# A change to a kernel

A Trainium2 kernel in raw Bass. Each change is traced through the code before it is run; then its result is given, and at the end why.

## The inputs

From the reference program:

~~~python
kernel_name = 'mk_pixart_resid_d4_seqx_r8_c10e00'
~~~

The reference program's inputs, by name, type and shape:

~~~text
x: float32 [64, 64, 128]
ctx_1024: float32 [64, 64, 128]
condB_tau: float32 [64]
fside_BxS2_0: float32 [64, 64]
condB_pt: float32 [64]
_lenS2: int32 [64]
L0_xcond_Wq: float32 [128, 128]
L0_xcond_bq: float32 [128]
L0_xcond_Wk: float32 [128, 128]
L0_xcond_bk: float32 [128]
L0_xcond_Wv: float32 [128, 128]
L0_xcond_bv: float32 [128]
L0_xcond_Wo: float32 [128, 128]
L0_xcond_bo: float32 [128]
L0_ffn_g_info: float32 [12, 2, 128]
L0_ffn_W_qkv: float32 [128, 384]
L0_ffn_W_proj: float32 [128, 128]
L0_ffn_b_proj: float32 [128]
L1_xcond_Wq: float32 [128, 128]
L1_xcond_bq: float32 [128]
L1_xcond_Wk: float32 [128, 128]
L1_xcond_bk: float32 [128]
L1_xcond_Wv: float32 [128, 128]
L1_xcond_bv: float32 [128]
L1_xcond_Wo: float32 [128, 128]
L1_xcond_bo: float32 [128]
L1_ffn_Wg: float32 [128, 8]
L1_ffn_We: float32 [128, 128]
L1_ffn_be: float32 [128]
L2_xcond_W_a: float32 [128, 128]
L2_xcond_W_c: float32 [128, 256]
L2_ffn_gate_w: float32 [128, 8]
L2_ffn_sh_gate: float32 [128, 256]
L2_ffn_sh_up: float32 [128, 256]
L2_ffn_sh_down: float32 [256, 128]
L2_ffn_rt_gate: float32 [8, 128, 256]
L2_ffn_rt_up: float32 [8, 128, 256]
L2_ffn_rt_down: float32 [8, 256, 128]
L3_xcond_Wq: float32 [128, 128]
L3_xcond_bq: float32 [128]
L3_xcond_Wk: float32 [128, 128]
L3_xcond_bk: float32 [128]
L3_xcond_Wv: float32 [128, 128]
L3_xcond_bv: float32 [128]
L3_xcond_Wo: float32 [128, 128]
L3_xcond_bo: float32 [128]
L3_ffn_Wr: float32 [8, 128]
L3_ffn_br: float32 [8]
L3_ffn_W1: float32 [8, 512, 128]
L3_ffn_b1: float32 [8, 512]
L3_ffn_W2: float32 [8, 128, 512]
L3_ffn_b2: float32 [8, 128]
~~~

## The kernel

This version passes the check below. Parts that the changes do not touch are left out, as marked.

~~~python
from contextlib import ExitStack
import numpy as np
import concourse.bass as bass
from concourse import mybir
from concourse.alu_op_type import AluOpType as ALU
ACT = mybir.ActivationFunctionType
AX = mybir.AxisListType
F32 = mybir.dt.float32
BF16 = mybir.dt.bfloat16
I32 = mybir.dt.int32
U32 = mybir.dt.uint32
B, S, D = 64, 64, 128
H, E = 16, 8
G = H // 2
TOK = B * S
TILES = TOK // 128
CHUNK = 512
CHUNKS = TOK // CHUNK
# ... lines 19 to 32 left out
CST = [("ident", 128), ("v_mask", 16), ("add_left", 128), ("head4", HPR), ("heads_pad", 48),
# ... lines 34 to 36 left out
       ("idx_col", 1), ("half_f", 128), ("slot_no", SLOTS), ("row_no", TILES), ("spare_row", SLOTS)]
# ... lines 38 to 42 left out
def constants():
# ... lines 44 to 47 left out
    parts = {
# ... lines 49 to 56 left out
        "not_first": np.tile(np.arange(TILES) > 0, NE)[None, :] + 0 * p[:, None],
# ... lines 58 to 65 left out
        "row_no": 128 * (SLOTS + np.arange(TILES))[None, :] + p[:, None],
# ... lines 67 to 69 left out
def wait_reuse(eng, semaphore, value):
    if not isinstance(value, int) or value > 0:
        eng.wait_ge(semaphore, value)
def pipeline(eng, count, period, lag, step):
    first = -(-max(lag + 1, period) // period)
    for k in range(first * period):
        step(k, k // period, k % period, lambda l, k=k: k - l >= 0)
    with eng.Fori(first, count // period) as turn:
        for u in range(period):
            step(turn * period + u, turn, u, lambda l: True)
    for k in range(count, count + lag):
        step(k, k // period, k % period, lambda l, k=k: k - l < count)
def unrolled(count, lag, step):
    for k in range(count + lag):
        step(k, k // 2, k % 2, lambda l, k=k: 0 <= k - l < count)
def build(nc, a, out):
    ctx = ExitStack()
    with ctx:
# ... lines 88 to 93 left out
        X = sb("X", [128, TILES, D])
        ctxT = sb("ctxT", [128, TOK])
        QT = sb("QT", [128, TILES * (D + 2)])
        ROW = [D + 2, D + 1]
        rows_of_x = [QT[:, 0:TILES * w].rearrange("p (t d) -> p t d", d=w) for w in ROW]
        KT = sb("KT", [128, TOK])
# ... lines 100 to 133 left out
        stats = sb("stats", [128, TILES, 6])
        lnw = sb("lnw", [128, 6, TILES])
        rstd = sb("rstd", [128, TILES])
        nmr = sb("nmr", [128, TILES])
# ... lines 138 to 141 left out
        tau_s = sb("tau_s", [128, B])
# ... lines 143 to 151 left out
        rt = sb("rt", [128, 4, NE, TILES])
# ... lines 153 to 158 left out
        logit = sb("logit", [128, NE, TILES])
        oh = sb("oh", [128, NE, TILES])
# ... lines 161 to 173 left out
        gate = sb("gate", [128, 4, TILES])
# ... lines 175 to 185 left out
        gcols = sb("gcols", [128, 2, TILES])
# ... lines 187 to 189 left out
        e_logit = kbd[0][:, 0:NE * TILES].rearrange("p (e t) -> p e t", e=NE)
        rw = sb("rw", [128, 2, NE])
        rb = sb("rb", [128, NE])
        dest = sb("dest", [128, TILES], U32)
# ... lines 194 to 212 left out
        XS_ROWS = NE * TOK + (SLOTS - TILES) * 128
# ... lines 214 to 238 left out
        stats_ready = sem("stats_ready")
        ln_step = sem("ln_step")
        rsqrt_ready = sem("rsqrt_ready")
        root_inverted = sem("root_inverted")
        norm_ready = sem("norm_ready")
# ... lines 244 to 248 left out
        k_proj = sem("k_proj")
        v_proj = sem("v_proj")
        ctx_first = sem("ctx_first")
        q_ready = sem("q_ready")
        k_ready = sem("k_ready")
# ... lines 254 to 370 left out
        CHAIN_STEPS = 7
# ... lines 372 to 407 left out
        def _(sp):
# ... lines 409 to 430 left out
            for h in range(2):
                sp.dma_start(gcols[64 * h:64 * h + 64, 0, :], a["pt2"][h:h + 1, :].broadcast_to([64, TILES])).then_inc(l2_loaded, 16)
# ... lines 433 to 467 left out
            def mixture(m):
# ... lines 469 to 501 left out
                sp.wait_ge(scattered, 16 * TILES * (m + 1))
# ... lines 503 to 520 left out
            for q in range(4):
                sp.wait_ge(x_updated, TILES * 7 + 8 * q + 8)
# ... lines 523 to 525 left out
        def _(pool):
# ... lines 527 to 532 left out
            for i in range(2):
                rows = slice(64 * i, 64 * i + 64)
# ... lines 535 to 567 left out
            def pause():
                nonlocal pauses
# ... lines 570 to 572 left out
            def scatter(m, q, first, last):
                at, n = GROUP_TILES[m][q]
                ts = slice(at, at + n)
                if first == 0:
# ... lines 577 to 579 left out
                    else:
                        pool.tensor_copy(rows_of_x[1][:, ts, D], row_no[:, ts]).then_inc(numbered, 1)
                        pool.wait_ge(numbered, q + 2)
                for t in range(at + first, at + last):
# ... lines 584 to 587 left out
                    if m == 1 and t == TILES - 3:
# ... lines 589 to 603 left out
            def registers():
                def step(k, turn, u, live):
                    s, r = u, (u + 1) % 2
                    if live(0):
                        wait_reuse(pool, reg_scores, k - 1)
                        pool.tensor_tensor(
                            reg_q[s][:, :].rearrange("p (b i q) -> p b i q", b=4, i=HPR),
                            QT[:, k * 4 * S:(k + 1) * 4 * S].rearrange("p (b s) -> p b s", b=4)[:, :, 0:REG]
                            .unsqueeze(2).broadcast_to([128, 4, HPR, REG]),
                            head4.unsqueeze(1).unsqueeze(3).broadcast_to([128, 4, HPR, REG]),
                            ALU.mult).then_inc(reg_staged, 1)
                    if live(1):
                        c = (k - 1) // 2
                        pool.wait_ge(v_ready, CHUNKS + c + 1)
                        pool.wait_ge(v_upper, CHUNKS + c + 1)
                        wait_reuse(pool, reg_pv, k - 2)
                        pool.tensor_copy(sc2[r][:, :].rearrange("p (g i d) -> p g i d", i=2, d=E),
                                         v_groups[:, 4 * G * (k - 1):4 * G * k, :, 0:E]).then_inc(reg_values, 1)
                unrolled(REG_STEPS, 1, step)
# ... lines 623 to 629 left out
            def mixture(m):
                ln, F, tiles, before = MOE[m]
                if m == 0:
                    pool.wait_ge(x_updated, TILES * 4)
# ... lines 634 to 638 left out
                def put_back(k, turn, u, live):
                    if u % 4 == 0:
                        pool.wait_ge(row_nos, before // 4 + 2 * turn + u // 4 + 1)
# ... lines 642 to 645 left out
                pipeline(pool, tiles, 8, 0, put_back)
# ... lines 647 to 649 left out
            for i in range(2):
                rows = slice(64 * i, 64 * i + 64)
# ... lines 652 to 659 left out
        def _(v):
            v.wait_ge(side_loaded, 48)
            v.tensor_scalar(tau_s[:, :], tau_b[:, :], float(E) ** -0.5, None, ALU.mult).then_inc(ln_step, 1)
            v.tensor_scalar(dl[:, 1, :], dl[:, 0, :], float(E) ** -0.5, None, ALU.mult).then_inc(ln_step, 1)
            v.wait_ge(ln_step, 2)
# ... lines 665 to 675 left out
            n_ln = 2
            def windows():
                v.wait_ge(cst_loaded, CST_DMAS * 16)
                v.wait_ge(l2_loaded, 80)
                v.tensor_scalar(winb[:, 2:3], winb[:, 0:1], -WINDOW, 0.0, ALU.add, ALU.max).then_inc(win_step, 1)
                v.tensor_scalar(winb[:, 3:4], winb[:, 0:1], WINDOW, None, ALU.add).then_inc(win_step, 1)
                v.tensor_copy(winb[:, 1:2], leni[:, :]).then_inc(win_step, 1)
                v.wait_ge(win_step, 3)
                v.tensor_tensor(winb[:, 3:4], winb[:, 3:4], winb[:, 1:2], ALU.min).then_inc(win_step, 1)
                v.tensor_scalar(wmask[:, 0, :], idx_row[0:64, :], winb[:, 2:3], -BIG, ALU.is_lt, ALU.mult).then_inc(win_step, 1)
                v.wait_ge(win_step, 5)
                v.tensor_scalar(wmask[:, 1, :], idx_row[0:64, :], winb[:, 3:4], -BIG, ALU.is_gt, ALU.mult).then_inc(win_step, 1)
                v.wait_ge(win_step, 6)
                v.tensor_tensor(wmaskb[:, :], wmask[:, 0, :], wmask[:, 1, :], ALU.min).then_inc(win_step, 1)
                v.tensor_scalar(gcols[:, 1, :], gcols[:, 0, :], idx_col, None, ALU.subtract).then_inc(gcol_step, 1)
                v.wait_ge(gcol_step, 1)
                v.tensor_tensor(gcols[:, 1, :], gcols[:, 1, :], gcols[:, 1, :], ALU.mult).then_inc(gcol_step, 1)
            def guides():
                v.wait_ge(g_loaded, 16)
                v.tensor_scalar(guide_pad, heads_pad, gcol[:, 0:1], None, ALU.mult).then_inc(sim_step, 1)
                v.tensor_tensor(gcol[:, 1:2], gcol[:, 0:1], gcol[:, 0:1], ALU.mult).then_inc(sim_step, 1)
            def tile_stats(ln, t):
                if ln == 0:
                    v.wait_ge(x_loaded, 64)
                else:
# ... lines 701 to 706 stand in the diff
                n = n_ln
                variance(slice(0, TILES), ln_step, n)
                v.wait_ge(rsqrt_ready, l + 1)
                inverse_root(slice(0, TILES), ln_step, n + 5, root_inverted, l + 1, norm_ready, 2 * l + 1)
                n_ln = n + CHAIN_STEPS
            def variance(ts, counter, n):
                me, mo, se, so = stats[:, ts, 1], stats[:, ts, 4], stats[:, ts, 2], stats[:, ts, 5]
                v.tensor_tensor(lnw[:, 0, ts], me, mo, ALU.add).then_inc(counter, 1)
                v.tensor_tensor(lnw[:, 1, ts], me, mo, ALU.subtract).then_inc(counter, 1)
                v.scalar_tensor_tensor(lnw[:, 2, ts], se, EPS * D, so, ALU.add, ALU.add).then_inc(counter, 1)
                v.wait_ge(counter, n + 2)
                v.scalar_tensor_tensor(lnw[:, 1, ts], lnw[:, 1, ts], 0.25, lnw[:, 1, ts], ALU.mult, ALU.mult).then_inc(counter, 1)
                v.wait_ge(counter, n + 4)
                v.scalar_tensor_tensor(lnw[:, 3, ts], lnw[:, 2, ts], 1.0 / D, lnw[:, 1, ts], ALU.mult, ALU.add).then_inc(counter, 1)
            def inverse_root(ts, counter, n, inverted, i, done, j):
                v.reciprocal(lnw[:, 5, ts], lnw[:, 4, ts]).then_inc(inverted, 1)
                v.wait_ge(inverted, i)
                newton(ts, counter, n, done, j)
            def newton(ts, counter, n, done, j):
                y, t = lnw[:, 5, ts], lnw[:, 1, ts]
                v.tensor_tensor(t, y, y, ALU.mult).then_inc(counter, 1)
                v.wait_ge(counter, n + 1)
                v.scalar_tensor_tensor(t, t, -0.5, lnw[:, 3, ts], ALU.mult, ALU.mult).then_inc(counter, 1)
                v.wait_ge(counter, n + 2)
                v.scalar_tensor_tensor(rstd[:, ts], t, 1.5, y, ALU.add, ALU.mult).then_inc(done, 1)
                v.wait_ge(done, j)
                v.scalar_tensor_tensor(nmr[:, ts], lnw[:, 0, ts], -0.5, rstd[:, ts], ALU.mult, ALU.mult).then_inc(done, 1)
            def normalise_half(ln, k, u):
                if ln not in SHARED_LN:
                    return
                wait_reuse(v, xt_in_psum, CHUNKS * ln + k - 1)
                for j in range(TPC // 2, TPC):
                    t = k * TPC + j
                    v.tensor_scalar(xn[u][:, j, :], X[:, bass.ds(t, 1), :].rearrange("p o d -> p (o d)"),
                                    rstd[:, bass.ds(t, 1)], nmr[:, bass.ds(t, 1)], ALU.mult, ALU.add).then_inc(xn_half, 1)
            def take_values(l, c, slot):
                v.wait_ge(v_proj, CHUNKS * l + c + 1)
                v.tensor_copy(v_groups[0:64, bass.ds(c * CHUNKS * G, CHUNKS * G), 0, 0:E],
                              psO[slot][0:64, :].rearrange("p (g d) -> p g d", d=E)).then_inc(v_ready, 1)
            def keys(l):
                v.wait_ge(cst_loaded, CST_DMAS * 16)
                def step(k, turn, u, live):
                    if live(0):
                        take_values(l, k, u)
                    if l == 0 and live(4):
# ... lines 752 to 761 stand in the diff
                        v.tensor_copy(xts[s][:, :], (psT, psY)[s][:, :]).then_inc(xt_ready, 1)
                    if live(2):
                        c = k - 2
                        r = u
                        v.wait_ge(q_proj, CHUNKS * l + c + 1)
                        v.scalar_tensor_tensor(
                            QT[:, bass.ds(c * CHUNK, CHUNK)].rearrange("p (b s) -> p b s", b=BPC),
                            psS[r][:, :].rearrange("p (b s) -> p b s", b=BPC), bqkv[:, l, 0:1],
                            tau[:, bass.ds(c * BPC, BPC)].unsqueeze(2).broadcast_to([128, BPC, S]),
                            ALU.add, ALU.mult).then_inc(q_ready, 1)
                v.wait_ge(w_loaded, W_DMAS * 16)
                v.wait_ge(norm_ready, 2 * ln + 2)
                pipeline(v, CHUNKS, 2, 2, step)
            def attention(l):
                wb = units_before[l]
                masked = l == 1
                def scores(u):
                    n = wb + u
                    sc = ps_sc[:, :].rearrange("p (r g k) -> p r g k", r=RG, k=S)
                    pr = P_s[u % 2].rearrange("p (t r i k) -> p t r i k", t=2, r=RG, k=S)
                    v.wait_ge(scores_ready, n + 1)
                    for t in range(2):
# ... lines 784 to 790 left out
                    for t in range(2):
                        g = slice(HPR * t, HPR * t + HPR)
# ... lines 793 to 813 left out
                def update(u):
# ... lines 815 to 817 left out
                    v.wait_ge(bo_added, TILES * l + t + 2)
# ... lines 819 to 858 left out
            def four_variances(j):
                v.wait_ge(stats_ready, TILES * 7 + 4 * j + 4)
                variance(slice(4 * j, 4 * j + 4), chain_step, CHAIN_STEPS * j)
            def four_norms(j):
                v.wait_ge(group_root, j + 1)
                newton(slice(4 * j, 4 * j + 4), chain_step, CHAIN_STEPS * j + 5, group_norm, 2 * j + 1)
# ... lines 865 to 870 left out
            def best_of(m, q):
# ... lines 872 to 874 left out
                ts = slice(first, first + size)
                by_tile = lambda x: x.rearrange("p e t -> p t e")
                over = lambda j: gate[:, j, ts].unsqueeze(1).broadcast_to([128, NE, size])
# ... lines 878 to 881 left out
                v.tensor_reduce(gate[:, 0, ts], by_tile(lg), AX.X, ALU.max).then_inc(group_step, 1)
# ... lines 883 to 888 left out
                v.tensor_reduce(gate[:, 1, ts], by_tile(eq), AX.X, ALU.max).then_inc(group_step, 1)
# ... lines 890 to 896 left out
            def place(m, q):
                n = GROUP_STEPS * (GROUPS * m + q)
                first, size = GROUP_TILES[m][q]
                ts = slice(first, first + size)
                v.wait_ge(group_step, n + 6)
                v.tensor_reduce(gate[:, 1, ts], part(m, 5, q).rearrange("p e t -> p t e"), AX.X, ALU.add).then_inc(group_step, 1)
                v.wait_ge(group_step, n + 7)
                v.tensor_copy(dest[:, ts], gate[:, 1, ts]).then_inc(placed, 1)
            def last_groups():
                v.wait_ge(group_norm, 16)
                for t in range(30, TILES):
# ... lines 908 to 914 left out
            def dispatch():
                norms(5)
# ... lines 917 to 922 left out
                v.wait_ge(norm_ready, 2 * 5 + 2)
                rows(0)
                rows(1)
                for k in range(2 * GROUPS + 2):
# ... lines 927 to 931 left out
                    elif q >= 0:
                        rank_of(0, q, psO[1][:, 64:128])
                        v.wait_ge(score_act, q + 1)
                        ts = slice(8 * q, 8 * q + 8)
                        v.tensor_scalar(rows_of_x[0][:, ts, D + 1], gate[:, 2, ts], 0.5, 0.5, ALU.mult, ALU.add).then_inc(scored, 1)
# ... lines 937 to 989 left out
            def registers():
                kept = [xts[i][:, 0:8 * REG_ROWS] for i in range(2)]
                def step(k, turn, u, live):
                    s = u
                    if live(0):
                        sc = psS[s][:, 0:4 * S].rearrange("p (b s) -> p b s", b=4)
                        v.wait_ge(reg_scores, k + 1)
                        wait_reuse(v, reg_shifted, k - 1)
                        v.tensor_reduce(mx[s][:, 0:4], sc, AX.X, ALU.max).then_inc(reg_max, 1)
                        wait_reuse(v, reg_exp, k - 1)
                        v.wait_ge(reg_max, k + 1)
                        v.tensor_tensor(reg_s[s].rearrange("p (b s) -> p b s", b=4), sc,
                                        mx[s][:, 0:4].unsqueeze(2).broadcast_to([128, 4, S]),
                                        ALU.subtract).then_inc(reg_shifted, 1)
                    if live(2):
                        v.wait_ge(reg_pv, k - 1)
                        wait_reuse(v, reg_kept, k - 3)
                        by_head = "p (x i q) -> p x i q"
                        v.tensor_tensor(kept[s].rearrange(by_head, i=HPR, q=REG), psO[s][:, 0:8 * REG_ROWS].rearrange(by_head, i=HPR, q=REG),
                                        head4.unsqueeze(1).unsqueeze(3).broadcast_to([128, 8, HPR, REG]),
                                        ALU.mult).then_inc(reg_masked, 1)
                        v.wait_ge(reg_masked, k - 1)
                        v.tensor_reduce(reg_all[:, k - 2].rearrange("p j (b q) -> p (j b) q", q=REG),
                                        kept[s].rearrange("p (x i q) -> p x q i", i=HPR, q=REG), AX.X, ALU.add).then_inc(reg_kept, 1)
                unrolled(REG_STEPS, 2, step)
            def prepare_own():
                def step(k, turn, u, live):
                    if live(0):
                        v.wait_ge(xt_in_psum, CHUNKS + k + 1)
                        v.tensor_copy(KT[:, bass.ds(k * CHUNK, CHUNK)], (psT, psY)[u][:, :]).then_inc(xt_ready, 1)
                    if live(1):
                        r = (u + 1) % 2
                        v.wait_ge(q_proj, CHUNKS + k)
                        v.tensor_scalar(QT[:, bass.ds((k - 1) * CHUNK, CHUNK)], psS[r][:, :], bqkv[:, 1, 0:1],
                                        float(E) ** -0.5, ALU.add, ALU.mult).then_inc(q_ready, 1)
                pipeline(v, CHUNKS, 2, 1, step)
            keys(0)
# ... lines 1027 to 1030 left out
            norms(0)
            prepare(0, 0, tau_s)
            attention(0)
            norms(1)
# ... lines 1035 to 1038 left out
            norms(2)
            keys(2)
            prepare(2, 2, tau_s)
# ... lines 1042 to 1045 left out
            def routing():
                n = 0
                by_tile = lambda x: x.rearrange("p e t -> p t e")
                best = lambda j: gate[:, j, :].unsqueeze(1).broadcast_to([128, NE, TILES])
# ... lines 1050 to 1054 left out
                v.scalar_tensor_tensor(rt[:, 1, :, :], rt[:, 0, :, :], 0.0, first_w.unsqueeze(2).broadcast_to([128, NE, TILES]),
# ... lines 1056 to 1074 left out
            def mixture1():
                norms(3)
                def step(k, turn, u, live):
                    if live(0):
                        normalise_half(3, k, u)
                    if live(1):
                        xt_evac(3, k - 1, (u + 1) % 2)
                    if live(2):
                        r = u
                        v.wait_ge(route_pe, k - 1)
                        for h, ps in enumerate((psS[r], psO[r])):
                            two = ps[:, 0:2 * (NE + D)].rearrange("p (t c) -> p t c", c=NE + D)
                            v.tensor_copy(logit[:, :, bass.ds((k - 2) * TPC + 2 * h, 2)],
                                          two[:, :, 0:NE].rearrange("p t e -> p e t")).then_inc(logit_half, 1)
                            v.tensor_tensor(Yt[:, bass.ds((k - 2) * CHUNK + 256 * h, 256)].rearrange("p (t d) -> p t d", d=D),
                                            two[:, :, NE:], be[:, :].unsqueeze(1).broadcast_to([128, 2, D]),
                                            ALU.add).then_inc(y_kept, 1)
                v.wait_ge(norm_ready, 2 * 3 + 2)
                pipeline(v, CHUNKS, 2, 2, step)
# ... lines 1094 to 1101 left out
                def update(k, turn, u, live):
# ... lines 1103 to 1109 left out
                pipeline(v, CHUNKS, 2, 1, update)
            def attention2():
                norms(4)
                def step(k, turn, u, live):
# ... lines 1114 to 1137 left out
                v.wait_ge(norm_ready, 2 * 4 + 2)
                pipeline(v, CHUNKS, 2, 5, step)
            mixture1()
            def mixture(m):
# ... lines 1142 to 1147 left out
                def done(ins):
                    nonlocal n
# ... lines 1150 to 1191 left out
                def expert_step(k, turn, u, live):
# ... lines 1193 to 1201 left out
                        v.tensor_copy(w_tile[s][:, 0:cols], wv[:, bass.ds(expert(u % 4) * cols, cols)]).then_inc(e_weights, 1)
                    if m == 1 and live(3):
                        us = (u + 5) % 8
                        v.wait_ge(e_out, before + k - 2)
                        if us % 4 == 0:
                            wait_reuse(v, rows_out[us // 4], 64 * (tiles // 8) + 64 * (turn - (1 if u < 3 else 0)))
                        v.tensor_tensor(ys[us // 4][:, 128 * (us % 4):128 * (us % 4) + 128], psO[(s + 1) % 2][:, 0:128],
                                        b2_all[:, bass.ds(e_back * D, D)], ALU.add).then_inc(e_y, 1)
                    if u % 4 == 3 and live(0):
                        v.wait_ge(e_turned, before + k + 1)
                        wait_reuse(v, rows_out[u // 4], 64 * (tiles // 8) * m + 64 * turn)
                        v.tensor_tensor(to_row[u // 4][:, :], by_row(xl[u // 4], m)[:, :, D], spare_row[:, bass.ds(k - 3, TPC)],
                                        ALU.max).then_inc(row_nos, 1)
                    if live(0):
                        v.wait_ge(e_turned, before + k + 1)
                        wait_reuse(v, e_hidden, before + k - 1)
                        v.tensor_copy(xT[s], (psT, psY)[s][:, 0:128]).then_inc(e_xT, 1)
                    if m == 0 and live(1):
                        r = (s + 1) % 2
                        v.wait_ge(e_act, before + k)
                        wait_reuse(v, e_out, before + k - 2)
                        v.tensor_tensor(hT[r][:, 0:F], act2[r][:, 0:F], psS[r][:, F:2 * F], ALU.mult).then_inc(e_h, 1)
# ... lines 1224 to 1230 stand in the diff
                        xc = X[:, k * TPC:k * TPC + TPC, :].rearrange("p t d -> p (t d)")
                        v.tensor_tensor(xc, QT[:, k * CHUNK:k * CHUNK + CHUNK], xc, ALU.add).then_inc(x_updated, TPC)
# ... lines 1233 to 1242 stand in the diff
        def _(act):
            act.dma_start(W[0][:, :, :], a["W"][0].rearrange("j d e -> d j e")).then_inc(w0_loaded, 16)
            act.dma_start(bqkv[:, :, :].rearrange("p l j -> p (l j)"), a["bqkv"]).then_inc(w0_loaded, 16)
            def rstds(ln):
# ... lines 1247 to 1253 stand in the diff
                    t = k * TPC + j
                    act.activation(xn[u][:, j, :], X[:, bass.ds(t, 1), :].rearrange("p o d -> p (o d)"),
                                   ACT.Identity, bias=nmr[:, bass.ds(t, 1)],
                                   scale=rstd[:, bass.ds(t, 1)]).then_inc(xn_ready, TPC // tiles)
            def take_keys(l, c, slot):
                act.wait_ge(k_proj, CHUNKS * l + c + 1)
                act.activation(KT[:, bass.ds(c * CHUNK, CHUNK)], psP[slot][:, :], ACT.Identity,
                               bias=bqkv[:, l, 1:2]).then_inc(k_ready, 1)
            def take_upper_values(l, c, slot):
                act.wait_ge(v_proj, CHUNKS * l + c + 1)
                act.activation(v_groups[64:128, bass.ds(c * CHUNKS * G, CHUNKS * G), 1, 0:E],
                               psO[slot][64:128, :].rearrange("p (g d) -> p g d", d=E), ACT.Copy).then_inc(v_upper, 1)
            def keys(l):
                def step(k, turn, u, live):
# ... lines 1268 to 1280 stand in the diff
                wb = units_before[l]
                def exponentials(u):
                    for t in range(2):
                        half_p = P_s[u % 2][:, 1024 * t:1024 * t + 1024]
                        act.wait_ge(shifted, 2 * (wb + u) + t + 1)
                        act.activation(half_p, half_p, ACT.Exp).then_inc(exp_ready, 1)
                def take_outputs(u):
                    n = wb + u
                    act.wait_ge(o_turned, n + 1)
                    wait_reuse(act, y_ready, n)
                    act.activation(ots[:, :], psY[:, 256:512], ACT.Copy).then_inc(o_evac, 1)
                def take_pair_and_outputs(p, u):
                    n = wb + u
                    act.wait_ge(o_turned, n + 1)
                    act.wait_ge(pair_turned, p + 1)
                    act.wait_ge(y_ready, n)
                    wait_reuse(act, pair_logits, p - 1)
                    act.activation(pair_and_o[p % 2], psY[:, :], ACT.Copy).then_inc(o_evac, 1)
                def four_roots(j):
                    ts = slice(4 * j, 4 * j + 4)
                    act.wait_ge(chain_step, CHAIN_STEPS * j + 5)
                    act.activation(lnw[:, 4, ts], lnw[:, 3, ts], ACT.Ln).then_inc(group_log, 1)
                    act.wait_ge(group_log, j + 1)
                    act.activation(lnw[:, 5, ts], lnw[:, 4, ts], ACT.Exp, scale=-0.5).then_inc(group_root, 1)
# ... lines 1305 to 1313 left out
                        act.wait_ge(p_turned, 4 * n + c + 1)
                        act.activation(P_t[:, 512 * c:512 * c + 512], ps_pt[:, 512 * (c % 2):512 * (c % 2) + 512],
                                       ACT.Copy).then_inc(p_evac, 1)
                        if l == 3 and c == 2 and u in (3, 5, 7, 9, 11, 13, 15):
                            four_roots((u - 3) // 2)
                if l == 3:
                    act.preload_act_table_set("natural_log_exp_and_others")
                for u in range(UNITS + 2):
                    if l == 3 and u >= PAIR_AT:
                        take_pair_and_outputs(u - PAIR_AT, u - 2)
                    elif u >= 2:
                        take_outputs(u - 2)
                    if 1 <= u <= UNITS:
                        turned(u - 1)
                    if u < UNITS:
                        exponentials(u)
                    if l == 3 and u >= PAIR_AT - 1:
                        normalise_rows(2 * (u - PAIR_AT + 1), 2 * (u - PAIR_AT + 1) + 2)
                if l == 3:
                    four_roots(7)
                    act.wait_ge(pair_turned, PAIRS + 1)
                    act.activation(last_xT[0][:, 0:256], psS[0][:, 0:256], ACT.Copy).then_inc(pair_xT, 1)
                    normalise_rows(28, 30)
# ... lines 1337 to 1347 stand in the diff
                    if live(1):
                        act.wait_ge(reg_turned, k)
                        wait_reuse(act, reg_pv, k - 2)
                        act.activation(Pt[r][:, 0:4 * RG * REG_ROWS].rearrange("p (g q) -> p g q", q=REG_ROWS),
                                       psP[r].rearrange("p (g q) -> p g q", q=32)[:, :, 0:REG_ROWS], ACT.Copy).then_inc(reg_evac, 1)
                    if live(0):
                        act.wait_ge(reg_shifted, k + 1)
                        wait_reuse(act, reg_turned, k - 1)
                        act.activation(reg_p[s].rearrange("p (b j s) -> p b j s", b=4, j=2),
                                       reg_s[s].rearrange("p (b s) -> p b s", b=4).unsqueeze(2).broadcast_to([128, 4, 2, S]),
                                       ACT.Exp).then_inc(reg_exp, 1)
                unrolled(REG_STEPS, 1, step)
                act.wait_ge(reg_pv, REG_STEPS)
            act.wait_ge(w0_loaded, 32)
            keys(0)
            rstds(0)
            prepare(0)
            attention(0)
            act.wait_ge(gcol_step, 2)
            act.activation(gcols[:, 1, :], gcols[:, 1, :], ACT.Exp, scale=-1.0 / DEV_POW).then_inc(gauss_ready, 1)
            rstds(1)
            prepare(1)
# ... lines 1370 to 1372 left out
            rstds(2)
            keys(2)
            prepare(2)
# ... lines 1376 to 1382 left out
            def mixture1():
                for c in range(4):
                    take_a(c)
                rstds(3)
                def step(k, turn, u, live):
                    normalise(3, k, u)
                pipeline(act, CHUNKS, 2, 0, step)
# ... lines 1390 to 1405 left out
            def attention2():
                rstds(4)
                act.wait_ge(gauss_ready, 1)
                def step(k, turn, u, live):
                    s, r = u, (u + 1) % 2
                    if live(4):
                        act.wait_ge(c_in_psum, k - 3)
                        wait_reuse(act, x_updated, TILES * 4 + TPC * (k - 5))
                        act.activation(th[s][:, :], psC[s][:, :], ACT.Tanh).then_inc(th_ready, 1)
                    if live(0):
                        normalise(4, k, u)
                    if live(3):
                        act.wait_ge(at_turned, k - 2)
                        wait_reuse(act, c_in_psum, k - 4)
                        for t in range(TPC):
                            act.activation(at2[r][:, 128 * t:128 * t + 128], psO[1][:, 128 * t:128 * t + 128], ACT.Copy,
                                           scale=gcols[:, 1, bass.ds((k - 3) * TPC + t, 1)]).then_inc(at_ready, 1)
                    if live(2):
                        act.wait_ge(nmx_ready, k - 1)
                        wait_reuse(act, at_turned, k - 3)
                        wait_reuse(act, rd2_ready, k - 3)
                        for t in range(TPC):
                            act.activation(sc2[s][:, 128 * t:128 * t + 128], psW[s][:, 128 * t:128 * t + 128], ACT.Exp,
                                           bias=nmx[s][:, t:t + 1], accum_out=den[s][:, 0, t:t + 1]).then_inc(e2_ready, 1)
                pipeline(act, CHUNKS, 2, 4, step)
            mixture1()
            def mixture(m):
# ... lines 1433 to 1442 left out
                if m == 0:
                    rstds(ln)
                    act.preload_act_table_set("silu_and_others")
# ... lines 1446 to 1460 left out
                def swish_step(k, turn, u, live):
                    s = u % 2
                    if live(0):
                        if u % 4 == 0:
                            act.wait_ge(tiles_loaded[u // 4], 64 * (turn + 1))
# ... lines 1466 to 1468 left out
                        act.wait_ge(e_hidden, k - 1)
                        wait_reuse(act, e_h, k - 3)
                        act.activation(act2[s][:, 0:F], psS[s][:, 0:F], ACT.Silu).then_inc(e_act, 1)
                    if live(3):
                        act.wait_ge(e_out, k - 2)
                        us = (u + 5) % 8
                        if us % 4 == 0:
                            wait_reuse(act, rows_out[us // 4], 64 * (turn - (1 if u < 3 else 0)))
                        act.activation(ys[us // 4][:, 128 * (us % 4):128 * (us % 4) + 128], psO[(s + 1) % 2][:, 0:128],
                                       ACT.Copy).then_inc(e_y, 1)
                def relu_step(k, turn, u, live):
                    s = u % 2
                    act.wait_ge(e_hidden, before + k + 1)
                    wait_reuse(act, e_out, before + k - 1)
                    for j in range(F // 128):
                        cols = slice(128 * j, 128 * j + 128)
                        done = act.activation(hT[s][:, cols], psS[s][:, cols], ACT.Relu, bias=w_tile[s][:, 512 + j:513 + j])
                    done.then_inc(e_h, 1)
                if m == 0:
                    act.wait_ge(sh_out, CHUNKS)
                    pipeline(act, tiles, 8, 3, swish_step)
                else:
# ... lines 1491 to 1499 stand in the diff
        def _(pe):
            pe.wait_ge(w0_loaded, 32)
            as_bf16 = cst[:, 0:256].bitcast(BF16)
            def keep_clock(bank, n):
                for _ in range(n):
                    pe.matmul(bank, as_bf16[:, 0:128], as_bf16, start=True, stop=True)
            def normalised(ln, k):
                pe.wait_ge(xn_ready, TPC * (CHUNKS * ln + k + 1))
                if ln in SHARED_LN:
                    pe.wait_ge(xn_half, TPC // 2 * (CHUNKS * SHARED_LN.index(ln) + k + 1))
            def project_kv(l, c, src, slot):
                w = W[l]
                wait_reuse(pe, k_ready, CHUNKS * l + c - 1)
                pe.matmul(psP[slot][:, :], w[:, 1, :], src, start=True, stop=True).then_inc(k_proj, 1)
                wait_reuse(pe, v_ready, CHUNKS * l + c - 1)
                wait_reuse(pe, v_upper, CHUNKS * l + c - 1)
                for b in range(BPC):
                    for i in range(2):
                        mm = pe.matmul(psO[slot][64 * i:64 * i + 64, 64 * b:64 * b + 64], src[:, S * b:S * b + S],
                                       w[:, 2, 64 * i:64 * i + 64], start=True, stop=True)
                mm.then_inc(v_proj, 1)
            def keys(l):
                def step(k, turn, u, live):
                    if l == 0:
                        pe.wait_ge(ctx_first if k < 2 else ctx_loaded, 16 if k < 2 else 48)
                    project_kv(l, k, ctxT[:, k * CHUNK:k * CHUNK + CHUNK], u)
                unrolled(CHUNKS, 0, step)
            def prepare(l, ln, kept=None):
                w = W[l]
                def step(k, turn, u, live):
                    s = u % 2
                    if live(0):
                        normalised(ln, k)
                        wait_reuse(pe, xt_ready, CHUNKS * ln + k - 1)
                        for j in range(TPC):
                            mm = pe.transpose((psT, psY)[s][:, 128 * j:128 * j + 128], xn[u][:, j, :], ident)
                        mm.then_inc(xt_in_psum, 1)
                    if live(1):
                        c = k - 1
                        r = (s + 1) % 2
                        pe.wait_ge(xt_ready, CHUNKS * ln + k)
                        wait_reuse(pe, q_ready, CHUNKS * l + k - 2)
                        x_t = xts[r][:, :] if kept is None else kept[:, bass.ds(c * CHUNK, CHUNK)]
                        pe.matmul(psS[r][:, :], w[:, 0, :], x_t, start=True, stop=True).then_inc(q_proj, 1)
                pipeline(pe, CHUNKS, 2, 1, step)
            def attention(l):
# ... lines 1546 to 1555 left out
                def scores(u):
# ... lines 1557 to 1559 left out
                    for r in range(RG):
                        rows = slice(32 * r, 32 * r + (3 if masked else 6))
# ... lines 1562 to 1571 left out
                    for t in range(2):
                        for b in range(2):
                            at = (UNIT * u + 2 * t + b) * S
                            for r in range(RG):
                                rows = slice(32 * r, 32 * r + 32)
# ... lines 1577 to 1580 left out
                def turn(u, c):
# ... lines 1582 to 1604 left out
                def turn_outputs(u):
                    n = wb + u
                    pe.wait_ge(ots_ready, n + 1)
                    wait_reuse(pe, x_updated, TILES * UPD_OF[l] + 2 * u if u else 0)
# ... lines 1609 to 1635 left out
                for u in range(UNITS + 2):
# ... lines 1637 to 1650 left out
                    if 1 <= u <= UNITS:
                        turn(u - 1, 0)
                        turn(u - 1, 1)
                        values(u - 1, 0)
                        turn(u - 1, 2)
# ... lines 1656 to 1661 left out
                    if 1 <= u <= UNITS:
                        values(u - 1, 1)
                        turn(u - 1, 3)
# ... lines 1665 to 1747 left out
            def mixture1():
                pe.wait_ge(w1f_loaded, 48)
                def step(k, turn, u, live):
                    if live(0):
                        turn_x(3, k, u)
                    if live(1):
                        r = (u + 1) % 2
                        pe.wait_ge(xt_ready, CHUNKS * 3 + k)
                        wait_reuse(pe, y_kept, 2 * (k - 2))
                        for j in range(TPC):
                            mm = pe.matmul((psS[r], psO[r])[j // 2][:, (NE + D) * (j % 2):(NE + D) * (j % 2 + 1)],
                                           xts[r][:, 128 * j:128 * j + 128], w1f[:, :], start=True, stop=True)
                        mm.then_inc(route_pe, 1)
                pipeline(pe, CHUNKS, 2, 1, step)
# ... lines 1762 to 1768 left out
            def attention2():
# ... lines 1770 to 1772 left out
                def step(k, turn, u, live):
# ... lines 1774 to 1803 left out
                pipeline(pe, CHUNKS, 2, 2, step)
            def mixture(m):
# ... lines 1806 to 1876 left out
                def expert_step(k, turn, u, live):
                    s = u % 2
                    if live(0):
                        if m == 0:
                            pe.wait_ge(e_scaled, k + 1)
                        elif u % 4 == 0:
                            pe.wait_ge(tiles_loaded[u // 4], 64 * (tiles // 8) * m + 64 * (turn + 1))
# ... lines 1884 to 1904 left out
                pipeline(pe, tiles, 8, 2, expert_step)
# ... lines 1906 to 1928 left out
            def registers():
# ... lines 1930 to 1934 left out
                def step(k, turn, u, live):
                    s, r = u, (u + 1) % 2
                    if live(0):
# ... lines 1938 to 1940 left out
                        for b in range(4):
                            at = k * 4 * S + S * b
                            for g in range(RG):
                                rows = slice(32 * g, 32 * g + 32)
# ... lines 1945 to 1974 left out
                unrolled(REG_STEPS, 2, step)
            keys(0)
# ... lines 1977 to 1984 left out
            prepare(0, 0)
            pe.wait_ge(rows_moved, 16 * DELTA_ROWS)
            attention(0)
            prepare(1, 1, KT)
# ... lines 1989 to 1991 left out
            keys(2)
            prepare(2, 2)
# ... lines 1994 to 1998 left out
            keys(3)
            prepare(3, 6)
# ... lines 2001 to 2004 left out
def kernel(**inputs):
# ... lines 2006 to 2027 left out
    arrays["pt2"] = np.ascontiguousarray(i["condB_pt"].reshape(TILES, 2).T)
    arrays["condB_pt"] = np.ascontiguousarray(i["condB_pt"].reshape(TILES, 2).T).reshape(B, 1)
    arrays["lenS2"] = np.ascontiguousarray(i["_lenS2"].reshape(TILES, 2).T).reshape(B, 1)
# ... lines 2031 to 2045 left out
~~~

## The check

Each version is built for the chip and then run in the instruction-level simulator with its race detector on. The run must end, and the outputs must be finite and agree with the reference within bounds. A version can fail by a data race, a semaphore race, a deadlock, NaN or inf, wrong values, a read of memory that it has not written, or a refusal by the build. The simulator fills memory that was never written with NaN and refuses most reads of bytes that still belong to an earlier tile. The race detector takes semaphore waits and drains, with what follows from them, as order. Queue order serves between TensorE's matmuls and transposes, except in the row-tile case below; on another engine it does not order a compute instruction's write after an earlier compute instruction's read, whatever the distance. It also counts as data races, when nothing orders them, two engines on one PSUM bank and 32-partition quadrant, reads included; two matmuls from different row tiles of one tiling mode into one bank and quadrant; and two Pool instructions in which different Q7 cores both read or both write the same 16 partitions, the cores being counted from each operand's start partition. A wait on an engine's compute instruction covers its earlier compute instructions. Most reads of SBUF or PSUM bytes last written under another tensor's name are refused, padding included.

## Change 1, to the kernel above

~~~diff
--- before.py
+++ after.py
@@ -701,6 +701,16 @@
                     v.wait_ge(x_updated, TILES * (ln - 1) + t + 1)
                 v.bn_stats(stats[:, bass.ds(t, 1), :].rearrange("p o c -> p (o c)"),
                            X[:, bass.ds(t, 1), :].rearrange("p o d -> p (o d)")).then_inc(stats_ready, 1)
+            def norms_of(ts, i):
+                nonlocal n_ln
+                n = n_ln
+                v.wait_ge(stats_ready, TILES * 6 + ts.stop)
+                variance(ts, ln_step, n)
+                n_ln = n + CHAIN_STEPS
+                def finish():
+                    v.wait_ge(rsqrt_ready, 7 + i)
+                    inverse_root(ts, ln_step, n + 5, root_inverted, 7 + i, norm_ready, 2 * (6 + i) + 1)
+                return finish
             def norms(l):
                 nonlocal n_ln
                 v.wait_ge(stats_ready, TILES * (l + 1))
@@ -752,10 +762,12 @@
                         for t in range(TPC):
                             tile_stats(0, (k - 4) * TPC + t)
                 pipeline(v, CHUNKS, 2, 4 if l == 0 else 0, step)
-            def prepare(l, ln, tau):
+            def prepare(l, ln, tau, between=None):
                 def step(k, turn, u, live):
                     if live(0):
                         normalise_half(ln, k, u)
+                        if between and isinstance(k, int) and k == 0:
+                            between()
                     if live(1):
                         s = (u + 1) % 2
                         v.wait_ge(xt_in_psum, CHUNKS * ln + k)
@@ -1224,7 +1236,6 @@
                 pipeline(v, tiles, 8, 1 if m == 0 else 3, expert_step)
                 if m == 0:
                     v.wait_ge(sh_added, CHUNKS)
-                    keys(3)
                 for q in range(4):
                     v.wait_ge(rows_back[q], 16 * (m + 1))
                     for k in range(2 * q, 2 * q + 2):
@@ -1233,10 +1244,15 @@
                     if m == 0:
                         for t in range(8 * q, 8 * q + 8):
                             tile_stats(6, t)
+                        if q == 1:
+                            finish_first = norms_of(slice(0, TILES // 2), 0)
+                        if q == 2:
+                            finish_first()
+            def second_norms():
+                norms_of(slice(TILES // 2, TILES), 1)()
             attention2()
             mixture(0)
-            norms(6)
-            prepare(3, 6, tau_s)
+            prepare(3, 6, tau_s, second_norms)
             attention(3)
             mixture(1)
         @block.scalar
@@ -1247,7 +1263,12 @@
                 act.wait_ge(ln_step, 2 + CHAIN_STEPS * ln + 5)
                 act.activation(lnw[:, 4, :], lnw[:, 3, :], ACT.Sqrt).then_inc(rsqrt_ready, 1)
                 act.wait_ge(norm_ready, 2 * ln + 2)
+            def root_of(ts, i):
+                act.wait_ge(ln_step, 2 + CHAIN_STEPS * (6 + i) + 5)
+                act.activation(lnw[:, 4, ts], lnw[:, 3, ts], ACT.Sqrt).then_inc(rsqrt_ready, 1)
             def normalise(ln, k, u):
+                if ln == 6 and isinstance(k, int) and k == 1:
+                    act.wait_ge(norm_ready, 2 * 7 + 2)
                 wait_reuse(act, xt_in_psum, CHUNKS * ln + k - 1)
                 tiles = TPC // 2 if ln in SHARED_LN else TPC
                 for j in range(tiles):
@@ -1268,13 +1289,16 @@
                     take_keys(l, k, u)
                     take_upper_values(l, k, u)
                 pipeline(act, CHUNKS, 2, 0, step)
-            def prepare(ln):
-                pipeline(act, CHUNKS, 2, 0, lambda k, turn, u, live: normalise(ln, k, u))
-            def take_own(c):
+            def prepare(ln, between=None):
+                def step(k, turn, u, live):
+                    normalise(ln, k, u)
+                    if between and isinstance(k, int) and k == 0:
+                        between()
+                pipeline(act, CHUNKS, 2, 0, step)
+            def take_all(l, c):
                 slot = c % 2
-                act.wait_ge(v_proj, CHUNKS + c + 1)
-                take_keys(1, c, slot)
-                take_upper_values(1, c, slot)
+                take_keys(l, c, slot)
+                take_upper_values(l, c, slot)
                 act.activation(v_groups[0:64, c * CHUNKS * G:c * CHUNKS * G + CHUNKS * G, 0, 0:E],
                                psO[slot][0:64, :].rearrange("p (g d) -> p g d", d=E), ACT.Copy).then_inc(v_ready, 1)
             def attention(l):
@@ -1337,11 +1361,11 @@
                     act.wait_ge(pair_turned, PAIRS + 2)
                     act.activation(last_xT[1], psS[1][:, :], ACT.Copy).then_inc(pair_xT, 1)
             def classes():
-                take_own(0)
+                take_all(1, 0)
                 act.wait_ge(sim_act, 1)
                 act.activation(n2[1][:, :], n2[0][:, :], ACT.Sqrt).then_inc(sim_act, 1)
                 for c in range(1, CHUNKS):
-                    take_own(c)
+                    take_all(1, c)
             def registers():
                 def step(k, turn, u, live):
                     s, r = u, (u + 1) % 2
@@ -1491,9 +1515,13 @@
                     pipeline(act, tiles, 8, 0, relu_step)
             attention2()
             mixture(0)
-            keys(3)
-            rstds(6)
-            prepare(6)
+            act.preload_act_table_set("sqrt_and_others")
+            for c in range(CHUNKS):
+                take_all(3, c)
+                if c == 5:
+                    root_of(slice(0, TILES // 2), 0)
+            act.wait_ge(norm_ready, 2 * 6 + 2)
+            prepare(6, lambda: root_of(slice(TILES // 2, TILES), 1))
             attention(3)
             mixture(1)
         @block.tensor
~~~

### Trace

1. Hunks in order.
   - DVE gains `norms_of(ts, i)`: `stats`, `lnw`, `rstd`, `nmr` by halves; `ln_step`, `rsqrt_ready`, `root_inverted`, `norm_ready`.
   - DVE `prepare` gains `between`, called at k == 0.
   - DVE `mixture(0)` loses `keys(3)`; the q loop starts the first half at q == 1 and finishes it at q == 2. `second_norms` replaces `norms(6)`.
   - ACT gains `root_of`, and a wait on `norm_ready` 16 in `normalise` for ln 6, k == 1.
   - ACT `prepare` gains `between`. `take_own(c)` becomes `take_all(l, c)` and loses `act.wait_ge(v_proj, CHUNKS + c + 1)` at its head.
   - `classes` calls `take_all(1, c)`.
   - The ACT tail runs `take_all(3, c)` with `root_of` at c == 5 in place of `keys(3)` and `rstds(6)`.

2. `ln_step` counts. `variance` increments five times and `newton` twice, so each norm is 7 = `CHAIN_STEPS`. After norms 0 to 5, `n_ln` = 2 + 42 = 44. The first half ends its variance at 49, and `root_of(.., 0)` waits for 2 + 42 + 5 = 49. `finish` passes n + 5 = 49, and newton waits for 50 and 51. The second half has n = 51, variance ends at 56, and ACT waits for 2 + 49 + 5 = 56. The counts agree.

3. Other counters. `rsqrt_ready` stands at 6 after six norms; the halves make 7 and 8, matching `7 + i`. `root_inverted` likewise reaches 7 and 8. `norm_ready` goes 12 → 13, 14 → 15, 16; ACT waits for 14 before chunk 0 and 16 at chunk 1. `stats_ready` needs 192 + 16 = 208 at q == 1, when tiles 0 to 15 are done, and 224 later.

4. Does DVE read `nmr` of tile 18 without a wait for 16? `newton` waits for 15 only, and the last `nmr` write is unwaited. At k = 4, `normalise_half` (if ln 6 is in `SHARED_LN`, a left-out line) first waits for `xt_in_psum` 48 + 3 = 51. That covers chunk 1's transpose, which follows ACT's chunk 1 normalise, which follows `act.wait_ge(norm_ready, 2 * 7 + 2)`. The read is ordered.

5. Are the `isinstance(k, int)` tests reached? ACT's pipeline has period 2, lag 0, so first = 1 and k = 0, 1 are Python integers. DVE's has lag 2, first = 2, so k = 0..3 are integers. Each `between` runs exactly once.

6. Can the tail deadlock? ACT at c == 5 waits for `ln_step` 49, which DVE reaches after `rows_back[1]`. DVE at q == 2 waits for `rsqrt_ready` 7, which needs chunks 0 to 5 from PE; PE's chunk c needs `k_ready`, `v_ready` and `v_upper` of 24 + c - 1, all now from ACT. DVE in `second_norms` waits for 8, which ACT gives after chunk 0. No cycle shows in the printed lines.

7. `take_all(3, c)`. PE's `keys(3)` takes src from `ctxT`, so an early write to `KT` does not touch src. `take_upper_values` waits for `v_proj` 24 + c + 1 on ACT before the lower copy of `psO[slot][0:64]`, so that copy is ordered after the V matmuls. Earlier PE reads of `v_groups` precede those matmuls on PE's queue. The table set `sqrt_and_others` is a real set, and the Trainium skill's page on ScalarE's activation LUTs says cheap functions such as copy and identity sit in every set.

8. The removed DVE `keys(3)` took with it `cst_loaded` and `v_proj` waits. DVE's later `QT` writes follow its `QT` reads through `tile_stats`' waits on `x_updated`. Nothing else printed on DVE needed `v_proj`.

9. Layer 1: what was the removed wait in `take_own` for? Before, ACT waited for `v_proj` 8 + c + 1 and only then wrote `KT` chunk c in `take_keys`. Now `take_all(1, c)` begins with `take_keys`, which waits for `k_proj` 8 + c + 1 and writes `KT[:, c * 512 : c * 512 + 512]`. The `v_proj` wait comes only afterwards, in `take_upper_values`.

10. Who reads `KT` chunk c then? DVE's `prepare_own` copies the transposed normalised rows into `KT` and to no other place, and PE runs `prepare(1, 1, KT)` with `x_t = kept[...]`. PE never calls `keys(1)` in the printed order. The call of `project_kv(1, c, ...)` is in left-out lines; the printed storage of layer 1's own rows is only `KT`, since `xts` is not written by `prepare_own`. So src of layer 1 is, by all that is printed, the `KT` chunk, and `take_keys` overwrites it in place.

11. Run c = 0 in `project_kv`. The K matmul reads src and increments `k_proj` to 9. Then `for b in range(BPC): for i in range(2):` issues 16 matmuls (BPC = 512 / 64 = 8) with `src[:, S * b:S * b + S]` as stationary operand, and only the last increments `v_proj`. ACT's `KT` write is released at `k_proj` 9. Between the K matmul and the V ones PE waits only for `v_ready` and `v_upper` of the chunk before last, never for ACT's `k_ready` of this chunk. Nothing orders the 16 reads against ACT's write of the same bytes.

12. Does some other wait restore the order? For a middle chunk, c = 4, ACT has finished chunk 3, so its last `v_proj` wait was for 12; chunk 4's V matmuls raise it to 13. For c = 7 the gap is 15 against 16. Queue order on TensorE keeps its matmuls in order but says nothing about ACT; as the Trainium skill's architecture overview states, engines run in parallel and synchronise only through semaphores. Every chunk of layer 1 is exposed. V values may also be computed from keys, but the detector reports the unordered pair first.

13. Forecast: the half-norm chain is consistently counted and closes. The fault lies earlier in execution, in layer 1: dropping the `v_proj` wait leaves ACT's in-place `KT` write unordered with PE's V reads. A data race is expected; the reservation is that the PE call naming src is left out.

Verdict before the run: it fails with a data race (chance of passing: 7 in 100).

### Result

The version failed with a data race.

~~~text
RaceCondition: Single-core race (core 0)
WRITE(KT) without proper synchronization with prior op READ(KT) which is PE instruction #1430, but this WRITE is only synchronized with PE instructions through #1428.
Prior Instruction I-10499 :  PE Matmult out=[dt.float32@ps_pt_set+65536:[[1024, 64], [1, 64]]] in=[dt.float32@W1_set+320:[[512, 128], [1, 64]], dt.float32@KT_set:[[4096, 128], [1, 64]]] start_tensor_calc=True stop_tensor_calc=True tile_size=(128, 64) tile_position=(0, 64) 
Current Instruction I-6745 : ACT Activation wait:S[k_proj]>=9 out=[dt.float32@KT_set:[[4096, 128], [1, 512]]] in=[dt.float32@ps_sc_set+1024:[[2048, 128], [1, 512]], dt.float32@bqkv_set+5:[[16, 128], [1, 1]], 1, 0] func=ActivationFunctionType.Identity  update:S[k_ready]++1
~~~

## Trying a fix

Steps 9 to 11 found this fault. The ACT write of `KT` waits for `k_proj` 9, covering PE through #1428; prior read #1430 is V matmul b = 0, i = 1. The repair restores the `v_proj` wait before `take_keys` for layer 1 alone, since layer 3 reads `ctxT`.

~~~diff
--- before.py
+++ after.py
@@ -1298,4 +1298,6 @@
             def take_all(l, c):
                 slot = c % 2
+                if l == 1:
+                    act.wait_ge(v_proj, CHUNKS + c + 1)
                 take_keys(l, c, slot)
                 take_upper_values(l, c, slot)
~~~

For chunk c of layer 1, `v_proj` 8 + c + 1 comes from the last of 16 V matmuls, so the write of `KT` follows all reads of that chunk. The wait stood there before the change and adds no cycle. No count moves. The remaining risk is a second fault in layer 3 or the half norms, likely resting on left-out lines; their printed counts and waits close. Chance of passing: 83 in 100.

The patched version passed the check.

The pass confirms that the `v_proj` wait closes the reported race, and that the half norms, `root_of` and layer 3's `take_all` pass together with it; no run tested these hunks alone, and the patched version was not run on a chip. The patch cures the fault. It gives up only layer 1's early start of the key copy; layer 3 keeps it. Calling `take_keys` last in `take_all` would also put the write of `KT` behind the `v_proj` wait in `take_upper_values`, but for layer 3 as well; that was not run.

## Why change 1 failed

The deciding rule comes from the message and the Trainium skill's architecture overview: engines run in parallel and only semaphores order them, so a wait on one matmul orders nothing against the matmuls issued after it. Before the change, the wait at the head of `take_own` protected these lines. A chip may thus compute V from keys already written: real harm (not run).

The trace in hindsight. Steps 9 to 11 decided it. The recounts hold: `ln_step` 49 and 56, `norm_ready` 14 and 16, `stats_ready` 208 and 224, `v_proj` 12 against 13 and 15 against 16.

Step 10 inferred the source of layer 1 from `kept=KT`, since the PE call is left out; the message's operand settles that. Step 12's claim that every chunk is exposed follows from the code, but the message shows only chunk 0.

Step 4 rested on the left-out `SHARED_LN`, with its condition stated. The first run stopped before the half-norm chain was tested. The patched version completes with that chain as the change wrote it, with no DVE wait for `norm_ready` 16, which agrees with steps 2 to 6.

To carry over. When a helper is generalised over layers and a wait that looks repeated further down is dropped, check for each layer whether any write that now comes before the remaining wait lands on bytes that another engine may still read after the semaphore that write does wait for.
